# A change to a kernel

A Trainium2 kernel in Tile. Each change is traced through the code before it is run; then its result is given, and at the end why.

## The inputs

From the reference program:

~~~python
kernel_name = 'mk_seq_preln_d1_jaxref_r8_923712'
_drawn_inputs = setup_inputs
def setup_inputs(seed: int=0):
    np.random.seed(seed)
    _w = jnp.asarray
    def _L0_attn_setup():
        import jax, jax.numpy as jnp
        import numpy as np
        D_MODEL = 128
        D_STATE = 16
        D_CONV = 4
        EXPAND = 2
        D_INNER = EXPAND * D_MODEL
        DT_RANK = (D_MODEL + 15) // 16
        BATCH = 2
        SEQLEN = 256
        key = jax.random.key(seed)
        ks = jax.random.split(key, 8)
        s = lambda k, shape, scale: jax.random.normal(k, shape, dtype=jnp.float32) * scale
        return {'x': s(ks[0], (BATCH, SEQLEN, D_MODEL), 1.0), 'W_in': s(ks[1], (D_MODEL, 2 * D_INNER), D_MODEL ** (-0.5)), 'conv_w': s(ks[2], (D_INNER, 1, D_CONV), 0.3), 'conv_b': jnp.zeros((D_INNER,), dtype=jnp.float32), 'W_x': s(ks[3], (D_INNER, DT_RANK + 2 * D_STATE), D_INNER ** (-0.5)), 'W_dt': s(ks[4], (DT_RANK, D_INNER), 2.0 * DT_RANK ** (-0.5)), 'b_dt': s(ks[5], (D_INNER,), 0.1), 'A_log': jnp.log(jnp.tile(jnp.arange(1, D_STATE + 1, dtype=jnp.float32), (D_INNER, 1))), 'D': jnp.ones((D_INNER,), dtype=jnp.float32), 'W_out': s(ks[6], (D_INNER, D_MODEL), D_INNER ** (-0.5))}
    _L0_attn_in = _L0_attn_setup()
    def _L0_ffn_setup():
        import jax, jax.numpy as jnp
        import numpy as np
        B, T, C = (4, 256, 128)
        E, FF, TOPK = (8, 256, 2)
        key = jax.random.key(seed)
        k1, k2, k3, k4 = jax.random.split(key, 4)
        s_in = 1.0 / np.sqrt(C)
        s_ff = 1.0 / np.sqrt(FF)
        return {'x': jax.random.normal(k1, (B, T, C), dtype=jnp.float32), 'gate_w': jax.random.normal(k2, (E, C), dtype=jnp.float32) * s_in, 'w1': jax.random.normal(k3, (E, FF, C), dtype=jnp.float32) * s_in, 'w2': jax.random.normal(k4, (E, C, FF), dtype=jnp.float32) * s_ff}
    _L0_ffn_in = _L0_ffn_setup()
    _d = {'L0_attn_x': _L0_attn_in['x'], 'L0_attn_W_in': _L0_attn_in['W_in'], 'L0_attn_conv_w': _L0_attn_in['conv_w'], 'L0_attn_conv_b': _L0_attn_in['conv_b'], 'L0_attn_W_x': _L0_attn_in['W_x'], 'L0_attn_W_dt': _L0_attn_in['W_dt'], 'L0_attn_b_dt': _L0_attn_in['b_dt'], 'L0_attn_A_log': _L0_attn_in['A_log'], 'L0_attn_D': _L0_attn_in['D'], 'L0_attn_W_out': _L0_attn_in['W_out'], 'L0_ffn_gate_w': _L0_ffn_in['gate_w'], 'L0_ffn_w1': _L0_ffn_in['w1'], 'L0_ffn_w2': _L0_ffn_in['w2']}
    _x0 = _d['L0_attn_x']
    _d['L0_attn_x'] = jax.random.normal(jax.random.fold_in(jax.random.key(seed), 1), (32, 256, 128), dtype=_x0.dtype)
    del _x0
    return _d
def setup_inputs(seed=0):
    import zlib
    import numpy as np
    out = dict(_drawn_inputs(seed))
    spreads = {'L0_attn_conv_b': (0.0, 0.1), 'L0_attn_D': (1.0, 0.2)}
    factors = {'L0_attn_b_dt': 3.332}
    for name, (base, spread) in spreads.items():
        noise = np.random.default_rng([zlib.crc32(name.encode()), seed]).standard_normal(out[name].shape)
        drawn = base * np.exp(spread * noise) if base else spread * noise
        out[name] = jnp.asarray(drawn.astype(out[name].dtype))
    for name, factor in factors.items():
        out[name] = (out[name] * factor).astype(out[name].dtype)
    return out
~~~

## The kernel

This version passes the check below. Lines that stand in the diff are not repeated here, as marked.

~~~python
from contextlib import ExitStack
import concourse.bass as bass
import concourse.tile as tile
from concourse import mybir
# ... lines 5 to 10 stand in the diff
P = 128
BPT = 2
L = 256
TOK = BPT * L
Q = TOK // P
DI = 256
DC = DI // P
NS = 16
NP = NS // 2
RK = 8
KC = 4
PADL = 4
E = 8
FF = 256
# ... lines 25 to 38 stand in the diff
    tc: tile.TileContext,
    x: bass.AP,
    w_in: bass.AP,
    conv_w: bass.AP,
    conv_b: bass.AP,
    w_x: bass.AP,
    w_dt: bass.AP,
    b_dt: bass.AP,
    a_log: bass.AP,
    d_skip: bass.AP,
    w_out: bass.AP,
    gate_t: bass.AP,
    w1_t: bass.AP,
    w2_t: bass.AP,
    out: bass.AP,
):
    nc = tc.nc
    NT = x.shape[0] // TOK
    PSUM = bass.MemoryType.PSUM
    DRAM = bass.MemoryType.DRAM
    cp = ctx.enter_context(tc.tile_pool(name="const", bufs=1))
    pw = ctx.enter_context(tc.tile_pool(name="pw", bufs=2))
    ps_y = ctx.enter_context(tc.tile_pool(name="ps_y", bufs=1, space=PSUM))
    ps_u = ctx.enter_context(tc.tile_pool(name="ps_u", bufs=1, space=PSUM))
    ps_d = ctx.enter_context(tc.tile_pool(name="ps_d", bufs=1, space=PSUM))
    ps_w = ctx.enter_context(tc.tile_pool(name="ps_w", bufs=4, space=PSUM))
# ... lines 65 to 284 stand in the diff
            y = d["y"] = ps_y.tile([P, Q, P], F32, tag="y", name=f"y_{i}_{c}")
# ... lines 286 to 302 stand in the diff
                    start=False,
# ... lines 304 to 322 stand in the diff
                    po[:, q, :],
                    d["yt", c][:, q * P : (q + 1) * P],
                    wo_sb[:, c, :],
# ... lines 326 to 383 stand in the diff
                    pe[:, q, :],
                    hs[:, f, q * P : (q + 1) * P],
                    w2_sb[:, e, f, :],
# ... lines 387 to 394 stand in the diff
                )
            nc.gpsimd.tensor_tensor(x2, x2, sc, ALU.add)
        else:
            for q in range(Q):
# ... lines 399 to 479 stand in the diff
    L0_attn_conv_w,
    L0_attn_conv_b,
    L0_attn_W_x,
    L0_attn_W_dt,
    L0_attn_b_dt,
    L0_attn_A_log,
    L0_attn_D,
    L0_attn_W_out,
    L0_ffn_gate_w,
    L0_ffn_w1,
    L0_ffn_w2,
):
    import numpy as np
    import concourse.bacc as bacc
    from concourse.bass_utils import run_bass_kernel_spmd
    def per_channel(a):
        a = np.asarray(a)
        return np.moveaxis(a.reshape((DC, P) + a.shape[1:]), 0, 1)
    arrays = {
        "x": np.asarray(L0_attn_x).reshape(-1, P),
        "w_in": np.asarray(L0_attn_W_in),
        "conv_w": np.asarray(L0_attn_conv_w).reshape(DI, KC).T,
        "conv_b": per_channel(L0_attn_conv_b),
        "w_x": np.asarray(L0_attn_W_x),
        "w_dt": np.asarray(L0_attn_W_dt),
        "b_dt": np.asarray(L0_attn_b_dt).reshape(1, DI),
        "a_log": per_channel(L0_attn_A_log),
        "d_skip": per_channel(L0_attn_D),
        "w_out": np.asarray(L0_attn_W_out),
        "gate_t": np.asarray(L0_ffn_gate_w).T,
        "w1_t": np.transpose(np.asarray(L0_ffn_w1), (2, 0, 1)),
        "w2_t": np.transpose(np.asarray(L0_ffn_w2).reshape(E, P, FC, P), (3, 0, 2, 1)),
    }
    arrays = {f"in_{k}": np.ascontiguousarray(v) for k, v in arrays.items()}
    nc = bacc.Bacc("TRN2", target_bir_lowering=False, num_devices=1)
    args = [
        nc.dram_tensor(k, v.shape, mybir.dt.from_np(v.dtype), kind="ExternalInput").ap()
        for k, v in arrays.items()
    ]
    o = nc.dram_tensor("out", arrays["in_x"].shape, F32, kind="ExternalOutput").ap()
    with tile.TileContext(nc) as tc:
        mamba_moe_kernel(tc, *args, o)
    r = run_bass_kernel_spmd(nc, [arrays], core_ids=[0])
    return r.results[0]["out"].reshape(np.shape(L0_attn_x))
~~~

## The check

Each version is built for the chip and then run in the instruction-level simulator with its race detector on. The run must end, and the outputs must be finite and agree with the reference within bounds. A version can fail by a data race, a semaphore race, a deadlock, NaN or inf, wrong values, a read of memory that it has not written, or a refusal by the build. The simulator fills memory that was never written with NaN and refuses most reads of bytes that still belong to an earlier tile. Tile gives a tile its slot at its first write; tiles of one tag take their slots in the order in which the code first writes them, while other ready work may be reordered; a deadlock over slots is found when the kernel is built. The race detector takes semaphore waits and drains, with what follows from them, as order. Queue order serves between TensorE's matmuls and transposes, except in the row-tile case below; on another engine it does not order a compute instruction's write after an earlier compute instruction's read, whatever the distance. It also counts as data races, when nothing orders them, two engines on one PSUM bank and 32-partition quadrant, reads included; two matmuls from different row tiles of one tiling mode into one bank and quadrant; and two Pool instructions in which different Q7 cores both read or both write the same 16 partitions, the cores being counted from each operand's start partition. A wait on an engine's compute instruction covers its earlier compute instructions. Most reads of SBUF or PSUM bytes last written under another tensor's name are refused, padding included.

## Change 1, to the kernel above

~~~diff
--- before.py
+++ after.py
@@ -5,6 +5,7 @@
 from concourse.masks import make_identity
 from concourse._compat import with_exitstack
 F32 = mybir.dt.float32
+F32R = mybir.dt.float32r
 AF = mybir.ActivationFunctionType
 ALU = mybir.AluOpType
 AX = mybir.AxisListType
@@ -25,14 +26,23 @@
 FC = FF // P
 EPS = 1e-5
 STEPS = DC * NP
-BIG = 3.0e38
+DT0 = 2 * NS
+ONE = DT0 + RK
+HR = 64
+EXP_SET = "natural_log_exp_and_others"
 NDA = 9
 NB = 4
-NC_ = 5
-SILU_AT = 4
-EXP_AT = 10
-MOE_ACT = (1, 4, 6)
-NSMALL = 1.0e-38
+NC_ = 4
+NH = 3
+NHS = 8
+ON_ACT = (0, 1, 2, 7)
+T_YSUM, T_INPUT, T_SCAN = 0.0, 0.1, 0.55
+DECAYS_AT = {
+    0: -2.0, 1: -1.8, 2: -1.0, 3: -0.8, 4: 0.0, 5: 0.2, 6: 1.0, 7: 1.2, 8: 2.3,
+    9: 3.0, 10: 3.2, 11: 4.6, 12: 4.8, 13: 12.0, 14: 13.0, 15: 13.2,
+}
+IN_AT = (21.5, 22.5, 23.5, 24.3, 24.7, 25.3, 25.7, 26.5)
+OUT_AT = (26.7, 27.6, 28.6, 29.6, 30.6, 31.6, 32.6, 33.6)
 @with_exitstack
 def mamba_moe_kernel(
     ctx: ExitStack,
@@ -65,220 +75,273 @@
     dram = ctx.enter_context(tc.tile_pool(name="dram", bufs=2, space=DRAM))
     xq = x.rearrange("(n q p) d -> n p q d", q=Q, p=P)
     oq = out.rearrange("(n q p) d -> n p q d", q=Q, p=P)
-    def load_x(i, name):
-        t = pw.tile([P, Q, P], F32, tag="x", name=f"x_{name}{i}", bufs=3)
-        nc.sync.dma_start(out=t, in_=xq[i])
-        return t
-    x_first = load_x(0, "a")
+    ident = cp.tile([P, P], F32, name="ident")
     w_in_sb = cp.tile([P, 2 * DI], F32, name="w_in_sb")
-    nc.sync.dma_start(out=w_in_sb, in_=w_in)
-    wc_sb = cp.tile([P, KC, DI], F32, name="wc_sb")
-    nc.sync.dma_start(out=wc_sb, in_=conv_w.unsqueeze(0).to_broadcast([P, KC, DI]))
-    DT0 = 2 * NS
-    NR = DT0 + RK + 1
-    wx_sb = cp.tile([P, DC, NR], F32, name="wx_sb")
-    nc.gpsimd.memset(wx_sb[:, :, NR - 1 :], 0.0)
-    wx_v = w_x.rearrange("(c p) n -> p c n", p=P)
-    nc.sync.dma_start(out=wx_sb[:, :, :DT0], in_=wx_v[:, :, RK:])
-    nc.sync.dma_start(out=wx_sb[:, :, DT0 : DT0 + RK], in_=wx_v[:, :, :RK])
+    cb_sb = cp.tile([P, DC], F32, name="cb_sb")
+    wx_sb = cp.tile([P, DC, HR], F32, name="wx_sb")
+    one_sb = cp.tile([P, 1], F32, name="one_sb")
     wdt_sb = cp.tile([P, DI], F32, name="wdt_sb")
-    nc.sync.dma_start(out=wdt_sb[DT0 : DT0 + RK, :], in_=w_dt)
-    nc.sync.dma_start(out=wdt_sb[DT0 + RK : NR, :], in_=b_dt)
-    cb_sb = cp.tile([P, DC], F32, name="cb_sb")
-    nc.scalar.dma_start(out=cb_sb, in_=conv_b)
-    dsk_sb = cp.tile([P, DC], F32, name="dsk_sb")
-    nc.scalar.dma_start(out=dsk_sb, in_=d_skip)
-    al_sb = cp.tile([P, DC, NS], F32, name="al_sb")
-    nc.scalar.dma_start(out=al_sb, in_=a_log)
+    a_sb = cp.tile([P, DC, NS], F32, name="a_sb")
+    dd_sb = cp.tile([P, DC, P], F32, name="dd_sb")
+    mhalf = cp.tile([P, Q], F32, name="mhalf")
+    before = cp.tile([P, E, E], F32, name="before")
     wo_sb = cp.tile([P, DC, P], F32, name="wo_sb")
-    nc.sync.dma_start(out=wo_sb, in_=w_out.rearrange("(c p) m -> p c m", p=P))
-    gt_sb = cp.tile([P, E], F32, name="gt_sb")
-    nc.sync.dma_start(out=gt_sb, in_=gate_t)
-    w1_sb = cp.tile([P, E, FF], F32, name="w1_sb")
-    nc.sync.dma_start(out=w1_sb, in_=w1_t)
     w2_sb = cp.tile([P, E, FC, P], F32, name="w2_sb")
-    nc.sync.dma_start(out=w2_sb, in_=w2_t)
-    ident = cp.tile([P, P], F32, name="ident")
-    make_identity(nc, ident)
-    mhalf = cp.tile([P, Q], F32, name="mhalf")
-    nc.gpsimd.memset(mhalf, -0.5)
-    before = cp.tile([P, E, E], F32, name="before")
-    nc.gpsimd.memset(before, 1.0)
-    nc.gpsimd.affine_select(
-        out=before,
-        in_=before,
-        compare_op=ALU.is_gt,
-        fill=0.0,
-        base=0,
-        pattern=[[1, E], [-1, E]],
-        channel_multiplier=0,
-    )
-    a_sb = cp.tile([P, DC, NS], F32, name="a_sb")
-    nc.scalar.activation(a_sb, al_sb, AF.Exp)
-    nc.vector.tensor_scalar_mul(a_sb, a_sb, -1.0)
-    nc.vector.tensor_mul(
-        wc_sb, wc_sb, w_in_sb[:, :DI].unsqueeze(1).to_broadcast([P, KC, DI])
-    )
-    dd_sb = cp.tile([P, DC, P], F32, name="dd_sb")
-    for c in range(DC):
-        nc.vector.tensor_scalar_mul(dd_sb[:, c, :], ident, dsk_sb[:, c : c + 1])
-    da_bufs = []
-    for k in range(NDA):
-        t = cp.tile([P, 2, BPT, L], F32, name=f"da_{k}", tag=f"da_{k}")
-        nc.gpsimd.memset(t[:, :, :, 0:1], 0.0)
-        da_bufs.append(t)
-    xt_bufs = []
-    for k in range(2):
-        t = cp.tile([P, BPT, PADL + L], F32, name=f"xt_{k}", tag=f"xt_{k}")
-        nc.gpsimd.memset(t[:, :, :PADL], 0.0)
-        xt_bufs.append(t)
+    wc_r = [cp.tile([P, KC, DI], F32R, name=f"wc_r{k}") for k in range(2)]
+    wr_r = [cp.tile([P, DI], F32R, name=f"wr_r{k}") for k in range(2)]
+    w1_r = [cp.tile([P, E, FF], F32R, name=f"w1_r{k}") for k in range(2)]
+    gt_r = [cp.tile([P, E], F32R, name=f"gt_r{k}") for k in range(2)]
+    xt1_r = [cp.tile([P, BPT, PADL + L], F32R, name=f"xt1_r{k}") for k in range(2)]
+    da_bufs = [cp.tile([P, 2, BPT, L], F32, name=f"da_{k}") for k in range(NDA)]
+    PARTS = ((0, 1), (1, 0), (0, 0))
+    def split(parts, src, eng=None):
+        (eng or nc.vector).tensor_copy(parts[0], src)
+        nc.vector.tensor_tensor(parts[1], src, parts[0].bitcast(F32), ALU.subtract)
     def flat(t):
         return t.rearrange("p a b -> p (a b)")
     def psw(name):
         return ps_w.tile([P, TOK], F32, tag="w", name=name)
-    def layernorm(src, name, eng):
-        st = pw.tile([P, Q, 6], F32, tag="st", name=f"st_{name}")
-        mv = pw.tile([P, Q, 2], F32, tag="mv", name=f"mv_{name}")
+    def big(name):
+        return pw.tile([P, DC, TOK], F32, tag="hs", name=name, bufs=NHS)
+    st = {}
+    todo = []
+    def at(time, piece):
+        todo.append((time, len(todo), piece))
+    def load_x(i, what):
+        t = pw.tile([P, Q, P], F32, tag="x", name=f"x{what}_{i}", bufs=2)
+        nc.sync.dma_start(out=t, in_=xq[i])
+        return t
+    def setup_first():
+        st[0] = {"x": load_x(0, "a")}
+        nc.sync.dma_start(out=w_in_sb, in_=w_in)
+        cwb = big("cwb").rearrange("p c (k d) -> p (c k) d", d=DI)
+        nc.scalar.dma_start(out=cwb, in_=conv_w.unsqueeze(0).to_broadcast([P, KC, DI]))
+        nc.scalar.dma_start(out=cb_sb, in_=conv_b)
+        nc.gpsimd.memset(wx_sb, 0.0)
+        wx_v = w_x.rearrange("(c p) n -> p c n", p=P)
+        nc.sync.dma_start(out=wx_sb[:, :, :DT0], in_=wx_v[:, :, RK:])
+        nc.sync.dma_start(out=wx_sb[:, :, DT0 : DT0 + RK], in_=wx_v[:, :, :RK])
+        for r in (DT0, HR + DT0):
+            nc.sync.dma_start(out=wdt_sb[r : r + RK, :], in_=w_dt)
+            nc.sync.dma_start(out=wdt_sb[r + RK : r + RK + 1, :], in_=b_dt)
+        al = pw.tile([P, DC, NS], F32, tag="sm0", name="al", bufs=1)
+        nc.scalar.dma_start(out=al, in_=a_log)
+        dsk = pw.tile([P, DC], F32, tag="sm1", name="dsk", bufs=1)
+        nc.scalar.dma_start(out=dsk, in_=d_skip)
+        nc.gpsimd.memset(mhalf, -0.5)
+        make_identity(nc, ident)
+        for t in xt1_r:
+            nc.gpsimd.memset(t.bitcast(F32)[:, :, :PADL], 0.0)
+        for t in da_bufs:
+            nc.gpsimd.memset(t[:, :, :, 0:1], 0.0)
+        nc.vector.tensor_mul(
+            cwb, cwb, w_in_sb[:, :DI].unsqueeze(1).to_broadcast([P, KC, DI])
+        )
+        split(wc_r, cwb)
+        split(wr_r, w_in_sb[:, DI:])
+        nc.vector.tensor_add(one_sb, ident[:, ONE : ONE + 1], ident[:, HR + ONE : HR + ONE + 1])
+        nc.scalar.preload_act_table_set(EXP_SET)
+        nc.scalar.activation(a_sb, al, AF.Exp)
+        nc.vector.tensor_scalar_mul(a_sb, a_sb, -1.0)
+        for c in range(DC):
+            nc.vector.tensor_scalar_mul(dd_sb[:, c, :], ident, dsk[:, c : c + 1])
+    def setup_rest():
+        nc.sync.dma_start(out=wo_sb, in_=w_out.rearrange("(c p) m -> p c m", p=P))
+        gt = pw.tile([P, E], F32, tag="sm0", name="gt", bufs=1)
+        nc.sync.dma_start(out=gt, in_=gate_t)
+        split(gt_r, gt)
+        for hf in range(2):
+            w1h = big(f"w1h{hf}").rearrange("p c (e f) -> p (c e) f", f=FF)
+            es = slice(hf * E // 2, (hf + 1) * E // 2)
+            nc.sync.dma_start(out=w1h, in_=w1_t[:, es, :])
+            split([t[:, es, :] for t in w1_r], w1h)
+        nc.sync.dma_start(out=w2_sb, in_=w2_t)
+        nc.gpsimd.memset(before, 1.0)
+        nc.gpsimd.affine_select(
+            out=before,
+            in_=before,
+            compare_op=ALU.is_gt,
+            fill=0.0,
+            base=0,
+            pattern=[[1, E], [-1, E]],
+            channel_multiplier=0,
+        )
+    def ln_stats(i, src, what):
+        d = st[i]
+        sta = pw.tile([P, Q, 6], F32, tag="st", name=f"st_{what}{i}")
+        mv = d["mv"] = pw.tile([P, Q, 2], F32, tag="mv", name=f"mv_{what}{i}")
         for q in range(Q):
-            nc.vector.bn_stats(st[:, q, :], src[:, q, :])
+            nc.vector.bn_stats(sta[:, q, :], src[:, q, :])
         for q in range(Q):
-            nc.vector.bn_aggr(mv[:, q, :], st[:, q, :])
-        rs = pw.tile([P, Q], F32, tag="rs", name=f"rs_{name}")
-        ve = pw.tile([P, Q], F32, tag="ve", name=f"ve_{name}")
+            nc.vector.bn_aggr(mv[:, q, :], sta[:, q, :])
+        ve = pw.tile([P, Q], F32, tag="ve", name=f"ve_{what}{i}")
         nc.vector.tensor_scalar_add(ve, mv[:, :, 1], EPS)
+        rs = d["rs"] = pw.tile([P, Q], F32, tag="rs", name=f"rs_{what}{i}")
         nc.gpsimd.tensor_tensor(rs, ve, mhalf, ALU.pow)
-        xn = pw.tile([P, Q, P], F32, tag="xn", name=f"xn_{name}", bufs=1)
+    def ln_apply(i, src, what):
+        d = st[i]
+        mr = pw.tile([P, Q], F32, tag="mr", name=f"mr_{what}{i}")
+        nc.vector.scalar_tensor_tensor(mr, d["mv"][:, :, 0], -1.0, d["rs"], ALU.mult, ALU.mult)
+        xn = d["xn"] = pw.tile([P, Q, P], F32, tag="xn", name=f"xn_{what}{i}", bufs=1)
         for q in range(Q):
-            eng.tensor_scalar(
-                xn[:, q, :], src[:, q, :], mv[:, q, 0:1], rs[:, q : q + 1], ALU.subtract, ALU.mult
+            nc.scalar.activation(
+                xn[:, q, :],
+                src[:, q, :],
+                AF.Identity,
+                bias=mr[:, q : q + 1],
+                scale=d["rs"][:, q : q + 1],
             )
-        return xn
     def transposes(dst, src):
         for q in range(Q):
             nc.tensor.transpose(dst[:, q * P : (q + 1) * P], src[:, q, :], ident)
-    st = {}
-    def stage_a(i):
-        d = st[i] = {}
-        xin = x_first if i == 0 else load_x(i, "a")
-        xn = layernorm(xin, f"a{i}", nc.gpsimd)
-        yield
+    def load_in(i):
+        st[i] = {"x": load_x(i, "a")}
+    def norm1(i):
+        ln_stats(i, st[i]["x"], "a")
+    def norm1_apply(i):
+        ln_apply(i, st[i]["x"], "a")
+    def norm1_t(i):
         pt = psw(f"pt_a{i}")
-        transposes(pt, xn)
-        xt = xt_bufs[i % 2]
-        nc.scalar.copy(xt[:, :, PADL:], pt.rearrange("p (s t) -> p s t", s=BPT))
-        yield
-        d["pc"] = []
-        for c in range(DC):
-            pc = psw(f"pc_{i}_{c}")
-            pcv = pc.rearrange("p (s t) -> p s t", s=BPT)
-            o = PADL - KC + 1
-            for k in range(KC):
+        transposes(pt, st[i]["xn"])
+        v = pt.rearrange("p (s t) -> p s t", s=BPT)
+        nc.scalar.copy(xt1_r[0][:, :, PADL:], v)
+        nc.vector.tensor_tensor(
+            xt1_r[1][:, :, PADL:], v, xt1_r[0].bitcast(F32)[:, :, PADL:], ALU.subtract
+        )
+    def conv(i, c):
+        pc = st[i]["pc", c] = psw(f"pc_{i}_{c}")
+        pcv = pc.rearrange("p (s t) -> p s t", s=BPT)
+        o = PADL - KC + 1
+        k = 0
+        for a, b in PARTS:
+            for j in range(KC):
                 nc.tensor.matmul(
                     pcv,
-                    wc_sb[:, k, c * P : (c + 1) * P],
-                    xt[:, :, o + k : o + k + L],
+                    wc_r[a][:, j, c * P : (c + 1) * P],
+                    xt1_r[b][:, :, o + j : o + j + L],
                     start=(k == 0),
-                    stop=(k == KC - 1),
-                )
-            d["pc"].append(pc)
-            yield
-        d["xt1"] = xt
-    def stage_silu(i):
-        d = st[i]
-        u = d["u"] = pw.tile([P, DC, TOK], F32, tag="u", name=f"u_{i}")
-        for c in range(DC):
-            nc.scalar.activation(u[:, c, :], d["pc"][c], AF.Silu, bias=cb_sb[:, c : c + 1])
-        yield
+                    stop=(k == 3 * KC - 1),
+                )
+                k += 1
+    def silu_u(i, c):
+        u = st[i]["u", c] = pw.tile([P, TOK], F32, tag="u", name=f"u_{i}_{c}", bufs=3)
+        nc.scalar.activation(u, st[i].pop(("pc", c)), AF.Silu, bias=cb_sb[:, c : c + 1])
+    def project(i):
+        d = st[i]
         pd = psw(f"pd_{i}")
         for c in range(DC):
-            nc.tensor.matmul(
-                pd[:NR, :], wx_sb[:, c, :], u[:, c, :], start=(c == 0), stop=(c == DC - 1)
+            for s in range(BPT):
+                nc.tensor.matmul(
+                    pd[s * HR : (s + 1) * HR, :L],
+                    wx_sb[:, c, :],
+                    d["u", c][:, s * L : (s + 1) * L],
+                    start=(c == 0),
+                    stop=(c == DC - 1),
+                    skip_group_check=True,
+                )
+        s_sb = d["s"] = pw.tile([P, L], F32, tag="s", name=f"s_{i}", bufs=1)
+        nc.scalar.activation(s_sb, pd[:, :L], AF.Identity, bias=one_sb)
+        bc = d["bc"] = dram.tile([DT0, TOK], F32, tag="bc", name=f"bc_{i}")
+        for s in range(BPT):
+            nc.sync.dma_start(
+                out=bc[:, s * L : (s + 1) * L], in_=s_sb[s * HR : s * HR + DT0, :]
             )
-        s_sb = d["s"] = pw.tile([NR, TOK], F32, tag="s", name=f"s_{i}", bufs=1)
-        nc.scalar.activation(s_sb, pd[:NR, :], AF.Identity, bias=ident[:NR, NR - 1 : NR])
-        bc = d["bc"] = dram.tile([DT0, TOK], F32, tag="bc", name=f"bc_{i}")
-        nc.sync.dma_start(out=bc, in_=s_sb[:DT0, :])
-        yield
-        g = d["g"] = pw.tile([P, Q, DI], F32, tag="g", name=f"g_{i}")
-        for s in range(BPT):
-            pg = psw(f"pg_{i}_{s}").rearrange("p (h d) -> p h d", h=L // P)
-            for hf in range(L // P):
+    def gates(i, s):
+        d = st[i]
+        if s == 0:
+            d["g"] = pw.tile([P, Q, DI], F32, tag="g", name=f"g_{i}")
+        pg = psw(f"pg_{i}_{s}").rearrange("p (h d) -> p h d", h=L // P)
+        for hf in range(L // P):
+            for k, (a, b) in enumerate(PARTS):
                 nc.tensor.matmul(
                     pg[:, hf, :],
-                    d["xt1"][:, s, PADL + hf * P : PADL + (hf + 1) * P],
-                    w_in_sb[:, DI:],
+                    xt1_r[a][:, s, PADL + hf * P : PADL + (hf + 1) * P],
+                    wr_r[b],
+                    start=(k == 0),
+                    stop=(k == 2),
+                )
+        nc.scalar.activation(d["g"][:, s * (L // P) : (s + 1) * (L // P), :], pg, AF.Silu)
+    def delta_z(i):
+        d = st[i]
+        z = d["z"] = [psw(f"pz_{i}_{c}") for c in range(DC)]
+        for k in range(DC):
+            for s in range(BPT):
+                c = (k + s) % DC
+                r = slice(s * HR + DT0, s * HR + ONE + 1)
+                nc.tensor.matmul(
+                    z[c][:, s * L : (s + 1) * L],
+                    wdt_sb[r, c * P : (c + 1) * P],
+                    d["s"][r, :],
                     start=True,
                     stop=True,
                 )
-            nc.scalar.activation(
-                g[:, s * (L // P) : (s + 1) * (L // P), :], pg, AF.Silu
-            )
-            yield
-    def stage_delta(i):
-        d = st[i]
-        z = []
-        t = pw.tile([P, DC, TOK], F32, tag="hs", name=f"t_{i}", bufs=5)
+        t = d["t"] = big(f"t_{i}")
         for c in range(DC):
-            pz = psw(f"pz_{i}_{c}")
-            nc.tensor.matmul(
-                pz, wdt_sb[DT0:NR, c * P : (c + 1) * P], d["s"][DT0:NR, :], start=True, stop=True
-            )
-            nc.scalar.activation(t[:, c, :], pz, AF.Abs)
-            z.append(pz)
-        nc.scalar.activation(t, t, AF.Exp, scale=-1.0)
-        w = pw.tile([P, DC, TOK], F32, tag="hs", name=f"w_{i}", bufs=5)
-        nc.scalar.activation(w, t, AF.Identity, bias=1.0)
-        lw = pw.tile([P, DC, TOK], F32, tag="hs", name=f"lw_{i}", bufs=5)
-        nc.scalar.activation(lw, w, AF.Ln)
-        nc.vector.scalar_tensor_tensor(t, w, 1.0, t, ALU.subtract, ALU.subtract)
-        nc.vector.tensor_tensor(lw, lw, t, ALU.subtract)
+            nc.scalar.activation(t[:, c, :], z[c], AF.Abs)
+    def delta_exp(i):
+        d = st[i]
+        nc.scalar.preload_act_table_set(EXP_SET)
+        nc.scalar.activation(d["t"], d["t"], AF.Exp, scale=-1.0)
         de = d["de"] = pw.tile([P, DC, TOK], F32, tag="de", name=f"de_{i}")
-        for c in range(DC):
-            nc.vector.scalar_tensor_tensor(
-                de[:, c, :], z[c], 0.0, lw[:, c, :], ALU.max, ALU.add
-            )
+        nc.scalar.activation(de, d["t"], AF.Identity, bias=1.0)
+        nc.vector.scalar_tensor_tensor(d["t"], de, 1.0, d["t"], ALU.subtract, ALU.subtract)
+    def delta_ln(i):
+        de = st[i]["de"]
+        nc.scalar.activation(de, de, AF.Ln)
+        nc.vector.tensor_tensor(de, de, st[i]["t"], ALU.subtract)
+    def delta(i, c):
+        de = st[i]["de"]
+        nc.vector.scalar_tensor_tensor(
+            de[:, c, :], st[i]["z"][c], 0.0, de[:, c, :], ALU.max, ALU.add
+        )
     def pair(k):
         return k // NP, (k % NP if k < NP else STEPS - 1 - k)
+    def da_of(i, k):
+        return da_bufs[(i * STEPS + k) % NDA]
     def decays(i, k):
         c, p = pair(k)
-        da = da_bufs[(i * STEPS + k) % NDA]
         de = st[i]["de"][:, c, :].rearrange("p (s t) -> p s t", s=BPT)
         for m in range(2):
             n = 2 * p + m
             nc.scalar.activation(
-                da[:, m, :, 1:], de[:, :, 1:], AF.Exp, scale=a_sb[:, c, n : n + 1]
+                da_of(i, k)[:, m, :, 1:], de[:, :, 1:], AF.Exp, scale=a_sb[:, c, n : n + 1]
             )
     rows = {}
-    def load_rows(i, k):
+    def load_rows(i, k, what):
         _, p = pair(k)
-        for what, nb, back in (("b", NB, NB), ("c", NC_, NC_ - 1)):
-            if k >= NP and k < NP + back:
-                rows[what, i, k] = rows[what, i, STEPS - 1 - k]
-                continue
-            r = pw.tile([P, 2, TOK], F32, tag=f"r{what}", name=f"r{what}_{i}_{k}", bufs=nb)
-            o = (0 if what == "b" else NS) + 2 * p
-            nc.sync.dma_start(
-                out=r, in_=st[i]["bc"][o : o + 2, :].unsqueeze(0).to_broadcast([P, 2, TOK])
-            )
-            rows[what, i, k] = r
+        nb, o = (NB, 0) if what == "b" else (NC_, NS)
+        back = nb if what == "b" else nb - 1
+        if NP <= k < NP + back:
+            rows[what, i, k] = rows[what, i, STEPS - 1 - k]
+            return
+        r = pw.tile([P, 2, TOK], F32, tag=f"r{what}", name=f"r{what}_{i}_{k}", bufs=nb)
+        o += 2 * p
+        nc.sync.dma_start(
+            out=r, in_=st[i]["bc"][o : o + 2, :].unsqueeze(0).to_broadcast([P, 2, TOK])
+        )
+        rows[what, i, k] = r
+    def drive(i, c):
+        du = st[i]["du"] = ps_u.tile([P, TOK], F32, tag="du", name=f"du_{i}_{c}")
+        nc.vector.tensor_mul(du, st[i]["de"][:, c, :], st[i]["u", c])
+    def inputs(i, k):
+        d = st[i]
+        db = d["db"] = ps_d.tile([P, 2, TOK], F32, tag="db", name=f"db_{i}_{k}")
+        nc.vector.tensor_mul(
+            db, d["du"].unsqueeze(1).to_broadcast([P, 2, TOK]), rows["b", i, k]
+        )
     def scan(i, k):
         d = st[i]
-        c, p = pair(k)
-        if k % NP == 0:
-            du = d["du"] = ps_u.tile([P, TOK], F32, tag="du", name=f"du_{i}_{c}")
-            nc.vector.tensor_mul(du, d["de"][:, c, :], d["u"][:, c, :])
-        rb = rows[("b", i, k)]
-        rc = rows[("c", i, k)]
-        db = ps_d.tile([P, 2, TOK], F32, tag="db", name=f"db_{i}_{k}")
-        nc.vector.tensor_mul(db, d["du"].unsqueeze(1).to_broadcast([P, 2, TOK]), rb)
-        h = pw.tile([P, 2, TOK], F32, tag="h", name=f"h_{i}_{k}", bufs=4)
-        da = da_bufs[(i * STEPS + k) % NDA]
+        h = d["h", k] = pw.tile([P, 2, TOK], F32, tag="h", name=f"h_{i}_{k}", bufs=NH)
         nc.vector.tensor_tensor_scan(
-            flat(h), da.rearrange("p a b c -> p (a b c)"), flat(db), 0.0, ALU.mult, ALU.add
+            flat(h),
+            da_of(i, k).rearrange("p a b c -> p (a b c)"),
+            flat(d["db"]),
+            0.0,
+            ALU.mult,
+            ALU.add,
         )
-        nc.gpsimd.tensor_tensor(h, h, rc, ALU.mult)
-        return h
-    def ysum(i, k, h):
+        nc.gpsimd.tensor_tensor(h, h, rows["c", i, k], ALU.mult)
+    def ysum(i, k):
         d = st[i]
         c, p = pair(k)
         if k % NP == 0:
@@ -286,17 +349,17 @@
             for q in range(Q):
                 nc.tensor.matmul(
                     y[:, q, :],
-                    d["u"][:, c, q * P : (q + 1) * P],
+                    d["u", c][:, q * P : (q + 1) * P],
                     dd_sb[:, c, :],
                     start=(q == 0),
                     stop=False,
                     skip_group_check=True,
                 )
-        y = d["y"]
+        h = d.pop(("h", k))
         for m in range(2):
             for q in range(Q):
                 nc.tensor.matmul(
-                    y[:, q, :],
+                    d["y"][:, q, :],
                     h[:, m, q * P : (q + 1) * P],
                     ident,
                     is_transpose=True,
@@ -304,19 +367,20 @@
                     stop=(k % NP == NP - 1 and m == 1),
                     skip_group_check=True,
                 )
-    def gated(i, c):
-        d = st[i]
-        yz = pw.tile([P, Q, P], F32, tag="yz", name=f"yz_{i}_{c}", bufs=1)
+    def gate(i, c):
+        d = st[i]
+        yz = d["yz"] = pw.tile([P, Q, P], F32, tag="yz", name=f"yz_{i}_{c}", bufs=1)
         nc.vector.tensor_mul(yz, d["y"], d["g"][:, :, c * P : (c + 1) * P])
+    def gate_t_(i, c):
         pt = psw(f"pyt_{i}_{c}")
-        transposes(pt, yz)
-        yt = pw.tile([P, TOK], F32, tag=f"yt{c}", name=f"yt_{i}_{c}", bufs=1)
+        transposes(pt, st[i]["yz"])
+        yt = st[i]["yt", c] = pw.tile([P, TOK], F32, tag=f"yt{c}", name=f"yt_{i}_{c}", bufs=1)
         nc.scalar.copy(yt, pt)
-        d["yt", c] = yt
-    def stage_c(i):
-        d = st[i]
-        xin = load_x(i, "c")
-        po = psw(f"po_{i}").rearrange("p (q d) -> p q d", q=Q)
+    def load_res(i):
+        st[i]["x"] = load_x(i, "c")
+    def out_proj(i):
+        d = st[i]
+        po = d["po"] = psw(f"po_{i}").rearrange("p (q d) -> p q d", q=Q)
         for q in range(Q):
             for c in range(DC):
                 nc.tensor.matmul(
@@ -326,58 +390,88 @@
                     start=(c == 0),
                     stop=(c == DC - 1),
                 )
+    def norm2(i):
+        d = st[i]
         x2 = d["x2"] = pw.tile([P, Q, P], F32, tag="x2", name=f"x2_{i}", bufs=2)
-        nc.vector.tensor_add(x2, xin, po)
-        xn = layernorm(x2, f"c{i}", nc.gpsimd)
-        yield
+        nc.vector.tensor_add(x2, d["x"], d["po"])
+        ln_stats(i, x2, "c")
+    def norm2_apply(i):
+        ln_apply(i, st[i]["x2"], "c")
+    def norm2_t(i):
+        d = st[i]
         pt = psw(f"pt_c{i}")
-        transposes(pt, xn)
-        xt = d["xt"] = pw.tile([P, TOK], F32, tag="xt", name=f"xt_c{i}", bufs=1)
-        nc.scalar.copy(xt, pt)
-        yield
+        transposes(pt, d["xn"])
+        xt = d["xt"] = [
+            pw.tile([P, TOK], F32R, tag=f"xt{k}", name=f"xt{k}_{i}", bufs=1) for k in range(2)
+        ]
+        nc.scalar.copy(xt[0], pt)
+        nc.vector.tensor_tensor(xt[1], pt, xt[0].bitcast(F32), ALU.subtract)
+    def router_scores(i):
+        d = st[i]
         psc = psw(f"psc_{i}")[:, : Q * E].rearrange("p (q e) -> p q e", q=Q)
         for q in range(Q):
-            nc.tensor.matmul(
-                psc[:, q, :], xt[:, q * P : (q + 1) * P], gt_sb, start=True, stop=True
-            )
-        s = pw.tile([P, Q, E], F32, tag="sc", name=f"sc_{i}")
+            for k, (a, b) in enumerate(PARTS):
+                nc.tensor.matmul(
+                    psc[:, q, :],
+                    d["xt"][a][:, q * P : (q + 1) * P],
+                    gt_r[b],
+                    start=(k == 0),
+                    stop=(k == 2),
+                )
+        s = d["sc"] = pw.tile([P, Q, E], F32, tag="sc", name=f"sc_{i}")
         nc.vector.tensor_copy(s, psc)
+    def router_rank(i, part):
+        d = st[i]
+        s = d["sc"]
         s_j = s.unsqueeze(2).to_broadcast([P, Q, E, E])
         s_e = s.unsqueeze(3).to_broadcast([P, Q, E, E])
-        gtr = pw.tile([P, Q, E, E], F32, tag="gtr", name=f"gtr_{i}", bufs=1)
-        nc.vector.tensor_tensor(gtr, s_j, s_e, ALU.is_gt)
-        eq = pw.tile([P, Q, E, E], F32, tag="eq", name=f"eq_{i}", bufs=1)
-        nc.vector.tensor_tensor(eq, s_j, s_e, ALU.is_equal)
-        nc.vector.tensor_mul(eq, eq, before.unsqueeze(1).to_broadcast([P, Q, E, E]))
-        nc.vector.tensor_add(gtr, gtr, eq)
-        rank = pw.tile([P, Q, E], F32, tag="rank", name=f"rank_{i}")
-        nc.vector.tensor_reduce(rank, gtr, AX.X, ALU.add)
-        mx = pw.tile([P, Q], F32, tag="mx", name=f"mx_{i}")
-        nc.vector.tensor_reduce(mx, s, AX.X, ALU.max)
-        ex = pw.tile([P, Q, E], F32, tag="ex", name=f"ex_{i}")
-        nc.vector.tensor_sub(ex, s, mx.unsqueeze(2).to_broadcast([P, Q, E]))
-        nc.scalar.activation(ex, ex, AF.Exp)
+        if part == 0:
+            eq = d["eq"] = pw.tile([P, Q, E, E], F32, tag="eq", name=f"eq_{i}", bufs=1)
+            nc.vector.tensor_tensor(eq, s_j, s_e, ALU.is_equal)
+        elif part == 1:
+            eq = d["eq"]
+            nc.vector.tensor_mul(eq, eq, before.unsqueeze(1).to_broadcast([P, Q, E, E]))
+        elif part == 2:
+            gtr = d["gtr"] = pw.tile([P, Q, E, E], F32, tag="gtr", name=f"gtr_{i}", bufs=1)
+            nc.vector.tensor_tensor(gtr, s_j, s_e, ALU.is_gt)
+        elif part == 3:
+            nc.vector.tensor_add(d["gtr"], d["gtr"], d["eq"])
+        elif part == 4:
+            rank = d["rank"] = pw.tile([P, Q, E], F32, tag="rank", name=f"rank_{i}")
+            nc.vector.tensor_reduce(rank, d["gtr"], AX.X, ALU.add)
+        else:
+            mx = pw.tile([P, Q], F32, tag="mx", name=f"mx_{i}")
+            nc.vector.tensor_reduce(mx, s, AX.X, ALU.max)
+            ex = d["ex"] = pw.tile([P, Q, E], F32, tag="ex", name=f"ex_{i}")
+            nc.vector.tensor_sub(ex, s, mx.unsqueeze(2).to_broadcast([P, Q, E]))
+    def router_exp(i):
+        nc.scalar.activation(st[i]["ex"], st[i]["ex"], AF.Exp)
+    def router_weights(i):
+        d = st[i]
         cw = d["cw"] = pw.tile([P, Q, E], F32, tag="cw", name=f"cw_{i}")
-        nc.vector.scalar_tensor_tensor(cw, rank, 2.0, ex, ALU.is_lt, ALU.mult)
+        nc.vector.scalar_tensor_tensor(cw, d["rank"], 2.0, d["ex"], ALU.is_lt, ALU.mult)
         sm = pw.tile([P, Q], F32, tag="sm", name=f"sm_{i}")
         nc.vector.tensor_reduce(sm, cw, AX.X, ALU.add)
         nc.vector.reciprocal(sm, sm)
         nc.vector.tensor_mul(cw, cw, sm.unsqueeze(2).to_broadcast([P, Q, E]))
-        yield
     def moe_in(i, e):
         d = st[i]
-        hs = d["hs", e] = pw.tile([P, FC, TOK], F32, tag="hs", name=f"hs_{i}_{e}", bufs=5)
+        hs = d["hs", e] = big(f"hs_{i}_{e}")
         for f in range(FC):
             pf = psw(f"pf_{i}_{e}_{f}")
-            nc.tensor.matmul(
-                pf, w1_sb[:, e, f * P : (f + 1) * P], d["xt"], start=True, stop=True
-            )
+            for k, (a, b) in enumerate(PARTS):
+                nc.tensor.matmul(
+                    pf,
+                    w1_r[a][:, e, f * P : (f + 1) * P],
+                    d["xt"][b],
+                    start=(k == 0),
+                    stop=(k == 2),
+                )
             nc.scalar.activation(hs[:, f, :], pf, AF.Silu)
     def moe_out(i, e):
         d = st[i]
-        hs = d["hs", e]
-        x2, cw = d["x2"], d["cw"]
-        pe = psw(f"pe_{i}_{e}").rearrange("p (q d) -> p q d", q=Q)
+        hs = d.pop(("hs", e))
+        pe = d["pe", e] = psw(f"pe_{i}_{e}").rearrange("p (q d) -> p q d", q=Q)
         for q in range(Q):
             for f in range(FC):
                 nc.tensor.matmul(
@@ -387,8 +481,12 @@
                     start=(f == 0),
                     stop=(f == FC - 1),
                 )
-        if e in MOE_ACT:
-            sc = pw.tile([P, Q, P], F32, tag="sc_o", name=f"sco_{i}_{e}", bufs=1)
+    def moe_add(i, e):
+        d = st[i]
+        x2, cw = d["x2"], d["cw"]
+        pe = d.pop(("pe", e))
+        if e in ON_ACT:
+            sc = pw.tile([P, Q, P], F32, tag="sco", name=f"sco_{i}_{e}", bufs=1)
             for q in range(Q):
                 nc.scalar.activation(
                     sc[:, q, :], pe[:, q, :], AF.Copy, scale=cw[:, q, e : e + 1]
@@ -399,81 +497,63 @@
                 nc.vector.scalar_tensor_tensor(
                     x2[:, q, :], pe[:, q, :], cw[:, q, e : e + 1], x2[:, q, :], ALU.mult, ALU.add
                 )
-    def stage_moe(i):
-        for e in range(E):
-            moe_in(i, e)
-            if e >= 2:
-                moe_out(i, e - 2)
-            yield
-        for e in (E - 2, E - 1):
-            moe_out(i, e)
-            yield
+    def store(i):
         nc.sync.dma_start(out=oq[i], in_=st[i]["x2"])
         del st[i]
-    def run(g):
-        for _ in g:
-            pass
-    total = NT * STEPS
-    made = [0]
-    def make_decays(upto):
-        while made[0] < min(upto, total):
-            decays(made[0] // STEPS, made[0] % STEPS)
-            made[0] += 1
-    loaded = [0]
-    def make_rows(upto):
-        while loaded[0] < min(upto, total) and "bc" in st.get(loaded[0] // STEPS, {}):
-            load_rows(loaded[0] // STEPS, loaded[0] % STEPS)
-            loaded[0] += 1
-    with tc.manual_schedule(engines={mybir.EngineType.Activation}):
-        run(stage_a(0))
-        run(stage_silu(0))
-        make_rows(NB)
-        stage_delta(0)
-        pend = []
-        for i in range(NT):
-            c_gen = stage_c(i - 1) if i > 0 else iter(())
-            a_gen = stage_a(i + 1) if i + 1 < NT else iter(())
-            silu = None
-            for k in range(STEPS):
-                gk = i * STEPS + k
-                if k < SILU_AT:
-                    make_decays(i * STEPS + SILU_AT - 1 + 2 + 2 * k)
-                elif k >= EXP_AT:
-                    if k == EXP_AT and i + 1 < NT:
-                        stage_delta(i + 1)
-                    make_decays(gk + 3 + (k - EXP_AT) // 2)
-                make_rows(gk + NB)
-                h = scan(i, k)
-                pend.append((i, k, h))
-                if len(pend) > 1:
-                    ysum(*pend.pop(0))
-                    pi, pk, _ = (i, k - 1, None) if k > 0 else (i - 1, STEPS - 1, None)
-                    if pk % NP == NP - 1:
-                        gated(pi, pk // NP)
-                        if pk == STEPS - 1:
-                            next(c_gen, None)
-                if 0 < k < SILU_AT:
-                    next(c_gen, None)
-                    next(a_gen, None)
-                    if k >= 2:
-                        next(a_gen, None)
-                if k == SILU_AT:
-                    run(c_gen)
-                    run(a_gen)
-                    sg = stage_silu(i + 1) if i + 1 < NT else iter(())
-                    mg = stage_moe(i - 1) if i > 0 else iter(())
-                    next(sg, None)
-                if SILU_AT <= k < EXP_AT:
-                    next(mg, None)
-                    next(sg, None)
-                    next(mg, None)
-                elif k >= EXP_AT:
-                    next(mg, None)
-        while pend:
-            ysum(*pend.pop(0))
-        gated(NT - 1, DC - 1)
-        run(stage_c(NT - 1))
-        run(stage_moe(NT - 1))
+    at(-100, setup_first)
+    at(-9.0, setup_rest)
+    for i in range(NT):
+        o = i * STEPS
+        def on(time, fn, *args, o=o, i=i):
+            at(o + time, lambda: fn(i, *args))
+        if i > 0:
+            on(-26.0, load_in)
+        on(-23.3, norm1)
+        on(-21.6, norm1_apply)
+        on(-15.4, norm1_t)
+        on(-12.9, conv, 0)
+        on(-11.9, conv, 1)
+        on(-11.0, silu_u, 0)
+        on(-10.9, silu_u, 1)
+        on(-10.6, project)
+        on(-8.6, gates, 0)
+        on(-8.4, gates, 1)
+        on(-5.9, delta_z)
+        on(-5.0, delta_exp)
+        on(-4.2, delta_ln)
+        on(-3.6, delta, 0)
+        on(-3.3, delta, 1)
+        for k in range(STEPS):
+            on(DECAYS_AT[k], decays, k)
+            on(max(k - NB, -4) + 0.6 if k < NP else k - NB + 0.6, load_rows, k, "b")
+            on(max(k - NC_, -4) + 1.6 if k < NP else k - NC_ + 1.6, load_rows, k, "c")
+            if k % NP == 0:
+                on(k + T_INPUT - 0.05, drive, k // NP)
+            on(k + T_INPUT, inputs, k)
+            on(k + T_SCAN, scan, k)
+            on(k + 2 + T_YSUM, ysum, k)
+        for c in range(DC):
+            e = (c + 1) * NP
+            on(e + 1.2, gate, c)
+            on(e + 1.8, gate_t_, c)
+        on(14.0, load_res)
+        on(18.4, out_proj)
+        on(19.2, norm2)
+        on(20.3, norm2_apply)
+        on(21.0, norm2_t)
+        on(21.6, router_scores)
+        for k in range(6):
+            on(22.2 + 0.4 * k, router_rank, k)
+        on(27.9, router_exp)
+        on(27.95, router_weights)
+        for e in range(E):
+            on(IN_AT[e], moe_in, e)
+            on(OUT_AT[e], moe_out, e)
+            on(max(OUT_AT[e] + 0.7, 28.0), moe_add, e)
+        on(35.0, store)
+    with tc.manual_schedule():
+        for _, _, piece in sorted(todo, key=lambda v: v[:2]):
+            piece()
 def kernel(
     L0_attn_x,
     L0_attn_W_in,
~~~

### Trace

1. Hunks in order.
- Constants: `F32R` is new; `NC_` 5 to 4; `NH = 3`, `NHS = 8`; tables of times `DECAYS_AT`, `IN_AT`, `OUT_AT`.
- Setup: split float32r weights `wc_r`, `wr_r`, `w1_r`, `gt_r`, one `xt1_r` pair, `wx_sb` padded to 64 columns, `wdt_sb` rows at 32 and 96, `one_sb`; staging tiles in tags `hs`, `sm0`, `sm1`.
- Layernorm: apply moved to ScalarE, new tag `mr`.
- Conv, gates, router and MoE-in: three float32r products each. `project` writes `pd` in two 64-partition halves; `delta_z` uses row tiles at 32 and 96.
- Delta: `t` in tag `hs`, `de` reused in place.
- Scan: `inputs`, `scan`, `ysum`, rows `rb`, `rc`, `h` with 3 slots.
- MoE: `moe_in`, `moe_out` and `moe_add` are separate pieces.
- Driver: pieces sorted by time, issued under `tc.manual_schedule()` with no engine list.

2. SBUF space. Const per partition: ident 512, w_in 2048, wx 512, wdt 1024, a 128, dd 1024, before 256, wo 1024, w2 8192, wc_r 8192, wr_r 2048, w1_r 16384, gt_r 64, xt1_r 4160, da 36864, three small ones 96: 82528. Pool `pw`: x 4096, hs 32768, small setup and statistics tags 608, xn 2048, u 6144, s 1024, g 8192, de 8192, rb 16384, rc 16384, h 12288, yz 2048, yt 4096, x2 4096, xt 4096, router tags 3200, sco 2048: 127712. The total is 210240 against about 212992, so it fits.

3. PSUM: y 1 bank, du 1, db 2, `ps_w` 4. Eight of eight banks.

4. Does a decay overwrite a `da` buffer before its scan? Scan k-9 is at k-8.45. k=9 is made at 3.0 after 0.55, k=12 at 4.8 after 3.55; the next tile's k=0 is at 14.0 after scan 7 at 7.55, and its k=8 at 18.3 after scan 15 at 15.55. Each decay precedes its own scan: 13 at 12.0, 15 at 13.2. Order holds.

5. Row slots. `rb` k=12 loads at 8.6; rows 4 to 7 are held, and row 7 had its last read in `inputs` 8 at 8.1. `rc` k=11 loads at 8.6, row 4 having ended at 4.55; k=12 at 9.6, row 7 having ended at 8.55. The old code likewise loaded row 12 once row 7 was done while 4 to 6 were held, so a slot is any released one. These close.

6. `u` has 3 slots: at 5.0 and 5.1 (times modulo 16) two new tiles join the one still held, `u_i_1`. `h`: `ysum` k-2 at k precedes `scan` k at k+0.55. `y`: `gate` at 9.2 lies between `ysum` 7 at 9.0 and `ysum` 8 at 10.0. `xn` lives 10.4 to 16.6 for the first norm and 4.3 to 5.0 for the second. No overlap.

7. `project`: the halves of `pd` lie in quadrants 0-1 and 2-3, each with its own `start=(c == 0)`, so no bits are cleared across. All 128 partitions are written, and `one_sb` is 1 at partitions 40 and 104. Values agree with the old bias row.

8. `delta_z`: order is (row 32, z0), (row 96, z1), (row 32, z1), (row 96, z0). Does anything order the second against the third? Both write bank z1 in all four quadrants from different row tiles. The third depends only on `s` and `wdt_sb`, already waited for. The Trainium skill's PSUM page says that two TensorE writes from different row tiles of one tiling mode into one bank and quadrant raise a collision. No printed wait stands between them, so this is a data race if the program is ever simulated.

9. Tag `hs`, 8 slots: does the fixed order ever need a ninth? Take tile 0's MoE, times absolute. `moe_in` for e=0..7 is at 21.5, 22.5, 23.5, 24.3, 24.7, 25.3, 25.7, 26.5. The first reader that releases one is `moe_out(0, 0)` at `OUT_AT[0]` = 26.7. `delta_z(2)` is at 32 - 5.9 = 26.1, and its line `t = d["t"] = big(f"t_{i}")` takes the same tag, first written by the Abs activation there.

10. Count at 26.1: hs_0_0 to hs_0_6 are 7, all still to be read; `t_2` is the eighth. At 26.5 `hs_0_7` is first written by `nc.scalar.activation(hs[:, f, :], pf, AF.Silu)`: a ninth live tile. `t_2` is last read in `delta_ln(2)` at 27.8, behind this Silu on ScalarE's order. hs_0_0 frees only after the matmuls of `moe_out(0, 0)`. `t_1`, `cwb` and `w1h` are long released and give nothing more.

11. Can TensorE run ahead to `moe_out(0, 0)` while ScalarE waits? Tag `w` has 4 slots. `z[0]` and `z[1]` of tile 2 are held until `delta` at 28.4 and 28.7. `moe_in(0, 7)` makes pf for f=0 and f=1: four held. `pe_0_0` needs a fifth. The pf tiles release only when the Silus read them, and the first Silu waits for an `hs` slot. The `z` tiles release after `delta_exp` and `delta_ln`, which come later on ScalarE.

12. The cycle is therefore: Silu into `hs_0_7` waits for release of `hs_0_0`; that waits for the `moe_out` matmuls; those wait for a `w` slot; that waits for the Silu. Under `manual_schedule()` with no engine list, ScalarE's `delta_exp` is not moved ahead. The same alignment recurs for each later tile up to the one with `delta_z(15)`.

13. Remaining places. `x` with 2 slots: c0 at 14.0 finds a1 ended, and a3 at 22 finds a2 ended at 10.4. `pe` tiles: 26.7, 27.6 with the two `z` would be exactly four without the pf pair. Whether the builder accepts the pads of `xt1_r` zeroed through `bitcast(F32)` is not shown in the printed lines.

14. Weighing. The slot cycle of steps 9 to 12 follows from the printed times and arises while building, before any simulation. The row-tile race of step 8 comes only in the simulator, so it ranks second. The forecast is a deadlock over slots found by the build.

Verdict before the run: it deadlocks (chance of passing: 4 in 100).

### Result

The version deadlocked.

~~~text
DeadlockException: Deadlock detected!
Tile pe_0_0_1195 (needed by I-1196, InstMatmult from kernel.py::477) is waiting for a slot of tag 'w' of pool 'ps_w' (bufs=4); all of that tag's slots are held by pf_0_7_0_1178, pf_0_7_1_1183, pz_2_0_1161, pz_2_1_1162.
Tile hs_0_7_1177 (needed by I-1182, InstActivation from kernel.py::470) is waiting for a slot of tag 'hs' of pool 'pw' (bufs=8); all of that tag's slots are held by hs_0_0_935, hs_0_1_978, hs_0_2_1015, hs_0_3_1055, hs_0_4_1073, hs_0_5_1110, hs_0_6_1128, t_2_1167.
Tile rb_1_15_1233 (needed by I-1234, InstDMACopy from kernel.py::319) is waiting for a slot of tag 'rb' of pool 'pw' (bufs=4); all of that tag's slots are held by rb_1_12_1071, rb_1_13_1126, rb_1_14_1193, rb_1_4_741.
If the tiles on a line above must be live at the same time, raise bufs= for their tag or give some of them another tag.
  line 600, in kernel: with tile.TileContext(nc) as tc:
~~~

## Trying a fix

Steps 9 to 12 hold: hs_0_7 finds the 8 hs slots held by hs_0_0 to hs_0_6 and t_2, and pe_0_0 finds four w slots taken. While t_2 takes an hs slot at 26.1 and pe_0_0 finds no free w slot, moe_in(0, 7) must follow moe_out(0, 0); a ninth slot exceeds SBUF. Step 8's shared banks get one row tile each.

~~~diff
--- before.py
+++ after.py
@@ -42,5 +42,5 @@
     9: 3.0, 10: 3.2, 11: 4.6, 12: 4.8, 13: 12.0, 14: 13.0, 15: 13.2,
 }
-IN_AT = (21.5, 22.5, 23.5, 24.3, 24.7, 25.3, 25.7, 26.5)
+IN_AT = (21.5, 22.5, 23.5, 24.3, 24.7, 25.3, 25.7, 26.8)
 OUT_AT = (26.7, 27.6, 28.6, 29.6, 30.6, 31.6, 32.6, 33.6)
 @with_exitstack
@@ -264,11 +264,10 @@
     def delta_z(i):
         d = st[i]
-        z = d["z"] = [psw(f"pz_{i}_{c}") for c in range(DC)]
-        for k in range(DC):
+        z = d["z"] = [psw(f"pz_{i}_{s}") for s in range(BPT)]
+        for c in range(DC):
             for s in range(BPT):
-                c = (k + s) % DC
                 r = slice(s * HR + DT0, s * HR + ONE + 1)
                 nc.tensor.matmul(
-                    z[c][:, s * L : (s + 1) * L],
+                    z[s][:, c * L : (c + 1) * L],
                     wdt_sb[r, c * P : (c + 1) * P],
                     d["s"][r, :],
@@ -277,6 +276,7 @@
                 )
         t = d["t"] = big(f"t_{i}")
-        for c in range(DC):
-            nc.scalar.activation(t[:, c, :], z[c], AF.Abs)
+        for s in range(BPT):
+            zv = z[s].rearrange("p (c t) -> p c t", c=DC)
+            nc.scalar.activation(t[:, :, s * L : (s + 1) * L], zv, AF.Abs)
     def delta_exp(i):
         d = st[i]
@@ -290,9 +290,8 @@
         nc.scalar.activation(de, de, AF.Ln)
         nc.vector.tensor_tensor(de, de, st[i]["t"], ALU.subtract)
-    def delta(i, c):
-        de = st[i]["de"]
-        nc.vector.scalar_tensor_tensor(
-            de[:, c, :], st[i]["z"][c], 0.0, de[:, c, :], ALU.max, ALU.add
-        )
+    def delta(i, s):
+        de = st[i]["de"][:, :, s * L : (s + 1) * L]
+        zv = st[i]["z"][s].rearrange("p (c t) -> p c t", c=DC)
+        nc.vector.scalar_tensor_tensor(de, zv, 0.0, de, ALU.max, ALU.add)
     def pair(k):
         return k // NP, (k % NP if k < NP else STEPS - 1 - k)
~~~

At 26.8, hs_0_0 is already read, so hs_0_1 to hs_0_7 and t_2 fill exactly 8 slots. The two z tiles and pe_0_0 leave one w slot, which the two pf tiles use in turn. The rb line clears once inputs(1, 11) runs. Each z bank now serves one row tile, and both delta pieces precede the first decay. SBUF is unchanged. The main risk is a fault that the deadlock hid, such as the float32r pads. Chance of passing: 72 in 100.

The patched version passed the check.

The pass confirms that the patched order builds and that the simulator accepts it; it was not run on a chip. The patch cures the slot cycle and gives up the lead of `moe_in(0, 7)` over `moe_out(0, 0)`. The demand that `moe_in(0, 7)` follow `moe_out(0, 0)` holds while `delta_z(2)` stays at 26.1, `t_2` takes one of the 8 slots of tag `hs` and tag `w` has no slot left for `pe_0_0`; `OUT_AT[0]` below 26.5 would meet it as well. By the slot count, a `delta_z(2)` placed after `moe_out(0, 0)` would also break this cycle, but that was not tried. The `delta_z` hunk was never tested alone, so its need is unproven.

## Why change 1 failed

The deciding rule comes from the message and the code: a tag's slots stay held until the last accesses to their tiles, here reads in the fixed order, have run. Before the change, each `moe_out(i, e - 2)` followed `moe_in(i, e)`, and the driver finished `stage_moe` before `stage_delta(i + 1)` at `EXP_AT`. The experts and the delta tiles of tag `hs` therefore never had to be live together.

On a chip. The build stops while the instructions are being ordered, so no program exists and nothing reaches a chip.

The trace in hindsight. Steps 9 to 12 decided it, and they hold. The result settles the slot count and that the first matmul of `moe_out(0, 0)` found no slot. Step 8's row-tile race was not run: in the failing `delta_z`, rows 96 and then 32 write one `z` bank with no printed wait between. The patched version does not have it, since `z[s][:, c * L : (c + 1) * L]` gives each row tile its own bank; no run shows whether the checker would have reported it. Step 13's doubt about the pads written through `bitcast(F32)` is not answered by the failing build, which stopped over slots; the patched version leaves those lines unchanged and was accepted. Step 2's space total recounts to 210240, and the patch leaves it there.

To carry over. When a change adds a tile to a shared tag, or fixes or moves the issue order of the pieces that use it, list the live tiles of that tag at each first write, and follow each awaited release through the other tags its reader needs.
